# A change to a kernel

A Trainium2 kernel in Tile for eight cores. Each change is traced through the code before it is run; then its result is given, and at the end why.

## The inputs

From the reference program:

~~~python
kernel_name = 'mk_adaln_d1_jaxref_r8_b87bcb'
_drawn_inputs = setup_float32
def setup_float32(seed: int=0):
    np.random.seed(seed)
    _w = jnp.asarray
    def _L0_attn_setup():
        import jax, jax.numpy as jnp
        import numpy as np
        NHEAD = 8
        ATTN_EPS = 1e-06
        LN_EPS = 1e-05
        def _layernorm(y, g, b):
            mu = jnp.mean(y, axis=-1, keepdims=True)
            var = jnp.var(y, axis=-1, keepdims=True)
            return (y - mu) * jax.lax.rsqrt(var + LN_EPS) * g + b
        key = jax.random.key(0)
        ks = jax.random.split(key, 6)
        B, L, D = (2, 1024, 128)
        s = 1.0 / np.sqrt(D)
        return {'x': jax.random.normal(ks[0], (B, L, D), jnp.float32), 'Wq': jax.random.normal(ks[1], (D, D), jnp.float32) * s, 'Wm': jax.random.normal(ks[2], (D, D), jnp.float32) * s, 'W1': jax.random.normal(ks[3], (D, 2 * D), jnp.float32) * s, 'W2': jax.random.normal(ks[4], (2 * D, D), jnp.float32) * (1.0 / np.sqrt(2 * D)), 'g1': jnp.ones((D,), jnp.float32), 'b1': jnp.zeros((D,), jnp.float32), 'g2': jnp.ones((D,), jnp.float32), 'b2': jnp.zeros((D,), jnp.float32)}
    _L0_attn_in = _L0_attn_setup()
    def _L0_ffn_setup():
        import jax, jax.numpy as jnp
        import numpy as np
        key = jax.random.key(0)
        k0, k1, k2, k3 = jax.random.split(key, 4)
        B, S, D, F, E = (8, 256, 128, 256, 8)
        x = jax.random.normal(k0, (B, S, D), dtype=jnp.float32)
        Wg = jax.random.normal(k1, (D, E), dtype=jnp.float32) * 0.02
        W1 = jax.random.normal(k2, (E, D, F), dtype=jnp.float32) * 0.02
        W2 = jax.random.normal(k3, (E, F, D), dtype=jnp.float32) * 0.02
        return {'x': x, 'Wg': Wg, 'W1': W1, 'W2': W2}
    _L0_ffn_in = _L0_ffn_setup()
    _L0_c = _w((lambda *s: np.random.randn(*s).astype(np.float32) * 0.05)(2, 128))
    _L0_wmod = _w((lambda *s: np.random.randn(*s).astype(np.float32) * 0.05)(128, 6 * 128) * 128 ** (-0.5))
    _d = {'L0_attn_x': _L0_attn_in['x'], 'L0_attn_Wq': _L0_attn_in['Wq'], 'L0_attn_Wm': _L0_attn_in['Wm'], 'L0_attn_W1': _L0_attn_in['W1'], 'L0_attn_W2': _L0_attn_in['W2'], 'L0_attn_g1': _L0_attn_in['g1'], 'L0_attn_b1': _L0_attn_in['b1'], 'L0_attn_g2': _L0_attn_in['g2'], 'L0_attn_b2': _L0_attn_in['b2'], 'L0_ffn_Wg': _L0_ffn_in['Wg'], 'L0_ffn_W1': _L0_ffn_in['W1'], 'L0_ffn_W2': _L0_ffn_in['W2'], 'L0_c': _L0_c, 'L0_wmod': _L0_wmod}
    _x0 = _d['L0_attn_x']
    _d['L0_attn_x'] = jax.random.normal(jax.random.fold_in(jax.random.key(0), 1), (2, 2048, 128), dtype=_x0.dtype)
    del _x0
    return _d
def setup_float32(seed=0):
    import zlib
    import numpy as np
    out = dict(_drawn_inputs(seed))
    spreads = {'L0_attn_g1': (1.0, 0.2),
     'L0_attn_b1': (0.0, 0.334),
     'L0_attn_g2': (1.0, 0.2),
     'L0_attn_b2': (0.0, 0.332)}
    factors = {'L0_ffn_Wg': 8.0, 'L0_ffn_W1': 8.0, 'L0_ffn_W2': 8.0}
    for name, (base, spread) in spreads.items():
        noise = np.random.default_rng([zlib.crc32(name.encode()), seed]).standard_normal(out[name].shape)
        drawn = base * np.exp(spread * noise) if base else spread * noise
        out[name] = jnp.asarray(drawn.astype(out[name].dtype))
    for name, factor in factors.items():
        out[name] = (out[name] * factor).astype(out[name].dtype)
    return out
def setup_inputs():
    return {k: jnp.asarray(v).astype(jnp.bfloat16) for k, v in setup_float32(0).items()}
~~~

## The kernel

This version passes the check below.

~~~python
from concourse import mybir
import concourse.bass as bass
F32 = mybir.dt.float32
BF16 = mybir.dt.bfloat16
F16 = mybir.dt.float16
I32 = mybir.dt.int32
I16 = mybir.dt.int16
ALU = mybir.AluOpType
ACT = mybir.ActivationFunctionType
AX = mybir.AxisListType
ENG = mybir.EngineType
GROUPS = [list(range(8))]
SC = 2.0 ** -11
def input_shard_spec():
    return {"L0_attn_x": (None, ("core_a", "core_b", "hbm"), None)}
def kernel(tc, ins, outs):
    nc = tc.nc
    ins = {k: v[tuple(slice(None) for _ in v.shape)] for k, v in ins.items()}
    out = outs[0][:, :, :]
    with (
        tc.sbuf_pool(name="cst", bufs=1) as cst,
        tc.sbuf_pool(name="wrk", bufs=1) as wrk,
        nc.allow_low_precision(reason="16-bit operands of matmuls"),
        tc.manual_schedule(engines={ENG.PE, ENG.DVE, ENG.Activation, ENG.Pool, ENG.SP}),
    ):
        body(tc, nc, ins, out, cst, wrk)
def body(tc, nc, ins, out, cst, wrk):
    V, A, G, PE, SP = nc.vector, nc.scalar, nc.gpsimd, nc.tensor, nc.sync
    def sb(shape, dt, name):
        return wrk.tile(shape, dt, name=name, tag=name)
    def ct(shape, dt, name):
        return cst.tile(shape, dt, name=name, tag=name)
    pools = [tc.psum_pool(name="pa", bufs=1)]
    pp = [pools[0].__enter__()]
    def ps(tag, shape, dt, name):
        return pp[0].tile(shape, dt, name=name, tag=tag)
    def mm(o, l, r, start=True, stop=True, **kw):
        return PE.matmul(o, l, r, start=start, stop=stop, skip_group_check=True, **kw)
    kv_all = sb([128, 8, 66], F16, "kv_all")
    key_all = sb([128, 8, 4], F32, "key_all")
    thr_all = sb([128, 8, 1], F32, "thr_all")
    o_all = [sb([128, 8, 256], BF16, "o_all%d" % b) for b in range(2)]
    x = sb([128, 2, 2, 128], BF16, "x")
    SP.dma_start(out=x[:], in_=ins["L0_attn_x"].rearrange("b (p t) d -> p b t d", t=2))
    cT = sb([128, 2], BF16, "cT")
    A.dma_start(out=cT[:], in_=ins["L0_c"].rearrange("b d -> d b"))
    A.preload_act_table_set("natural_log_exp_and_others")
    wmod = sb([128, 768], BF16, "wmod")
    SP.dma_start(out=wmod[:], in_=ins["L0_wmod"])
    wq = sb([128, 128], BF16, "wq")
    SP.dma_start(out=wq[:], in_=ins["L0_attn_Wq"])
    wmw2 = sb([128, 3, 128], BF16, "wmw2")
    SP.dma_start(out=wmw2[:, 0, :], in_=ins["L0_attn_Wm"])
    SP.dma_start(out=wmw2[:, 1:3, :], in_=ins["L0_attn_W2"].rearrange("(p k) d -> p k d", k=2))
    w1 = sb([128, 256], BF16, "w1")
    SP.dma_start(out=w1[:], in_=ins["L0_attn_W1"])
    gbc = sb([128, 4], BF16, "gbc")
    for i, n in enumerate(["g1", "g2", "b1", "b2"]):
        SP.dma_start(out=gbc[:, i:i + 1], in_=ins["L0_attn_" + n].rearrange("(d o) -> d o", o=1))
    wg = sb([128, 8], BF16, "wg")
    SP.dma_start(out=wg[:], in_=ins["L0_ffn_Wg"])
    wf1 = sb([128, 8, 256], BF16, "wf1")
    SP.dma_start(out=wf1[:], in_=ins["L0_ffn_W1"].rearrange("e d f -> d e f"))
    wf2 = sb([128, 8, 2, 128], BF16, "wf2")
    SP.dma_start(out=wf2[:], in_=ins["L0_ffn_W2"].rearrange("e (p k) d -> p e k d", k=2))
    ones = ct([128, 512], F16, "ones")
    V.memset(ones[:, 0:128], 1.0)
    V.memset(ones[:, 128:512], 1.0)
    epsL = ct([128, 1], F32, "epsL")
    V.memset(epsL[:], 1e-6 * SC)
    onesD = ct([128, 1], F16, "onesD")
    V.memset(onesD[:], 1.0 / 128)
    vt = sb([128, 4, 4, 33], F16, "vt")
    V.memset(vt[:, :, :, 32:33], 1.0)
    c1024 = ct([32, 128], BF16, "c1024")
    V.memset(c1024[:], 1024.0)
    c64 = ct([32, 128], BF16, "c64")
    V.memset(c64[:], 64.0)
    oneb = ct([32, 128], BF16, "oneb")
    V.memset(oneb[:], 1.0)
    eps = ct([128, 1], F32, "eps")
    V.memset(eps[:], 1e-5)
    neg1 = ct([128, 1], F32, "neg1")
    V.memset(neg1[:], -1.0)
    ident = ct([128, 128], F16, "ident")
    G.affine_select(ident[:], ones[:, 0:128], [[-1, 128]], ALU.is_equal, 0.0, base=0, channel_multiplier=1)
    identb = ct([128, 128], BF16, "identb")
    G.tensor_copy(identb[:], ident[:])
    cmat = ct([128, 128], F16, "cmat")
    G.tensor_scalar(cmat[:], ident[:], -1.0 / 128, 1.0, ALU.add, ALU.mult)
    identE = ct([128, 128, 8], F16, "identE")
    G.tensor_copy(identE[:], ident[:].unsqueeze(2).to_broadcast([128, 128, 8]))
    maskh = ct([128, 8], F16, "maskh")
    mtmp = ct([128, 8], F16, "mtmp")
    G.affine_select(mtmp[:], ones[:, 0:8], [[-16, 8]], ALU.is_ge, 0.0, base=0, channel_multiplier=1)
    G.affine_select(maskh[:], mtmp[:], [[16, 8]], ALU.is_ge, 0.0, base=15, channel_multiplier=-1)
    mask = ct([128, 8, 16], F16, "mask")
    maskf = mask[:].rearrange("p h v -> p (h v)")
    G.tensor_copy(mask[:], maskh[:].unsqueeze(2).to_broadcast([128, 8, 16]))
    iot = ct([128, 32, 4], BF16, "iot")
    G.iota(iot[:], [[1, 32], [0, 4]], base=0, channel_multiplier=0, allow_small_or_imprecise_dtypes=True)
    L2 = ct([128, 2, 32], F16, "L2")
    l2t = ct([128, 2, 32], F16, "l2t")
    for i in range(2):
        G.affine_select(l2t[:, i, :], ones[:, 0:32], [[-4, 32]], ALU.is_ge, 0.0, base=-4 * i, channel_multiplier=1)
        G.affine_select(L2[:, i, :], l2t[:, i, :], [[4, 32]], ALU.is_ge, 0.0, base=3 + 4 * i, channel_multiplier=-1)
    L1 = ct([128, 32], F16, "L1")
    G.tensor_sub(L1[:], L2[:, 0, :], L2[:, 1, :])
    Lsh = L2[:, 1, :]
    bm = ct([128, 4], F16, "bm")
    V.reduce_max(bm[:], ident[:].rearrange("p (a j) -> p j a", j=4), axis=AX.X)
    tieC = ct([128, 8, 4], F32, "tieC")
    for e in range(8):
        G.memset(tieC[:, e, :], 1.0 - e * 2.0 ** -20)
    wscr, wtag = [None], ["B7"]
    def warm(n):
        for _ in range(n):
            if wscr[0] is None:
                wscr[0] = ps(wtag[0], [128, 512], F32, "wscr")
            mm(wscr[0][:], ones[:, 0:128], ones[:])
    warm(6)
    st = sb([128, 4, 6], F32, "st")
    mv = sb([128, 4, 2], F32, "mv")
    ec = sb([128, 2], F32, "ec")
    rc = sb([128, 2], F32, "rc")
    sil = sb([128, 2], BF16, "sil")
    lnv = sb([128, 4], F32, "lnv")
    rstd1 = sb([128, 4], F32, "rstd1")
    xt = x[:].rearrange("p b t d -> p (b t) d")
    A.activation(ec[:], cT[:], ACT.Exp, scale=-1.0)
    V.bn_stats(st[:, 0, :], xt[:, 0, :])
    V.bn_stats(st[:, 1, :], xt[:, 1, :])
    V.tensor_scalar_add(ec[:], ec[:], 1.0)
    V.bn_stats(st[:, 2, :], xt[:, 2, :])
    V.reciprocal(rc[:], ec[:])
    V.bn_stats(st[:, 3, :], xt[:, 3, :])
    V.tensor_mul(sil[:], cT[:], rc[:])
    for t in range(4):
        V.bn_aggr(mv[:, t, :], st[:, t, :])
    A.activation(lnv[:], mv[:, :, 1], ACT.Ln, bias=eps[:])
    A.activation(rstd1[:], lnv[:], ACT.Exp, scale=-0.5)
    modp = ps("B0", [128, 6, 2], F32, "modp")
    for j in range(6):
        mm(modp[:, j, :], wmod[:, j * 128:(j + 1) * 128], sil[:])
    qt = [ps("B%d" % (1 + b), [128, 256], F32, "qt%d" % b) for b in range(2)]
    qf = [ps("B%d" % (3 + b), [128, 256], F32, "qf%d" % b) for b in range(2)]
    for i in range(2):
        mm(qt[i][:], ones[0:1, 0:128], ones[0:1, 0:256], stop=False)
        mm(qf[i][:], ones[0:1, 0:128], ones[0:1, 0:256], stop=False)
    mod = sb([128, 6, 2], F32, "mod")
    cab = sb([128, 2, 2], F32, "cab")
    V.tensor_copy(mod[:], modp[:])
    V.tensor_scalar_add(cab[:], modp[:, 1:5:3, :], 1.0)
    nmr = sb([128, 4], F32, "nmr")
    V.scalar_tensor_tensor(nmr[:], mv[:, :, 0], -1.0, rstd1[:], ALU.mult, ALU.mult)
    xn = sb([128, 4, 128], F16, "xn")
    xtp = [ps("B%d" % (5 + b), [128, 256], F16, "xtp%d" % b) for b in range(2)]
    V.tensor_scalar(xn[:, 0, :], xt[:, 0, :], mv[:, 0, 0:1], rstd1[:, 0:1], ALU.subtract, ALU.mult)
    A.activation(xn[:, 2, :], xt[:, 2, :], ACT.Identity, bias=nmr[:, 2:3], scale=rstd1[:, 2:3])
    G.tensor_scalar(xn[:, 3, :], xt[:, 3, :], rstd1[:, 3:4], nmr[:, 3:4], ALU.mult, ALU.add)
    V.tensor_scalar(xn[:, 1, :], xt[:, 1, :], mv[:, 1, 0:1], rstd1[:, 1:2], ALU.subtract, ALU.mult)
    warm(1)
    for t in range(4):
        PE.transpose(xtp[t // 2][:, (t % 2) * 128:(t % 2 + 1) * 128], xn[:, t, :], ident[:])
    hT = sb([128, 512], F16, "hT")
    h0, h1 = slice(0, 256), slice(256, 512)
    hb = [h0, h1]
    V.tensor_scalar(hT[:, h0], xtp[0][:], cab[:, 0, 0:1], mod[:, 0, 0:1], ALU.mult, ALU.add)
    A.activation(hT[:, h1], xtp[1][:], ACT.Identity, bias=mod[:, 0, 1:2], scale=cab[:, 0, 1:2])
    gg = mod[:, 2:6:3, :]
    sg = sb([128, 2, 2], F32, "sg")
    G.tensor_scalar(sg[:], gg, 0.0, 2.0, ALU.is_ge, ALU.mult)
    G.tensor_scalar(sg[:], sg[:], -1.0, 1.0, ALU.add, ALU.mult)
    gs = sb([128, 2, 2], F32, "gs")
    G.tensor_mul(gs[:], gg, sg[:])
    G.tensor_scalar(gs[:], gs[:], 0.25, 1.0, ALU.max, ALU.mult)
    G.tensor_mul(gs[:], gs[:], sg[:])
    bsum = sb([128, 1], F32, "bsum")
    G.tensor_add(bsum[:], gbc[:, 2:3], gbc[:, 3:4])
    gcol = sb([128, 5, 2], F16, "gcol")
    for i in range(2):
        G.tensor_mul(gcol[:, i, :], gs[:, 0, :], gbc[:, i:i + 1].to_broadcast([128, 2]))
    G.tensor_mul(gcol[:, 2, :], gs[:, 0, :], bsum[:].to_broadcast([128, 2]))
    for t in range(4):
        mm(qt[t // 2][:, (t % 2) * 128:(t % 2 + 1) * 128], hT[:, t * 128:(t + 1) * 128], wq[:], start=False)
    for b in range(2):
        mm(qf[b][:], wq[:], hT[:, hb[b]], start=False)
    wTp = ps("B5", [128, 3, 128], BF16, "wTp")
    for i in range(3):
        PE.transpose(wTp[:, i, :], wmw2[:, i, :], identb[:])
    et = sb([128, 2, 512], F16, "et")
    kt = sb([128, 2, 512], F16, "kt")
    def vin(b):
        return vt[:, 2 * b:2 * b + 2, :, 0:32], qt[b][:].rearrange("p (t j v) -> p t j v", t=2, j=4)
    def feat(i, b):
        V.scalar_tensor_tensor(kt[:, i, hb[b]], et[:, i, hb[b]], 1.0, (qf if i else qt)[b][:], ALU.min, ALU.max)
    A.activation(et[:, 0, h0], qt[0][:], ACT.Exp, bias=neg1[:])
    o, i = vin(1)
    V.tensor_scalar_add(o, i, -1.0)
    A.activation(et[:, 0, h1], qt[1][:], ACT.Exp, bias=neg1[:])
    feat(0, 0)
    o, i = vin(0)
    A.activation(o, i, ACT.Identity, bias=neg1[:])
    feat(0, 1)
    kvp = ps("B0", [128, 2, 33], F32, "kvp")
    for b in (1, 0):
        for j in range(4):
            for t2 in range(2):
                t = b * 2 + t2
                mm(kvp[32 * j:32 * j + 32, b, :], kt[:, 0, t * 128 + 32 * j:t * 128 + 32 * j + 32], vt[:, t, j, :], start=(t2 == 0), stop=(t2 == 1), tile_position=(0, 32 * j))
    kv_mine = sb([128, 66], F16, "kv_mine")
    V.tensor_scalar_mul(kv_mine[:], kvp[:].rearrange("p b c -> p (b c)"), SC)
    with tc.collective(replica_groups=GROUPS, shared_outs=[kv_all[:], key_all[:], thr_all[:], o_all[0][:], o_all[1][:]], sems=5) as cc:
        cc.remote_dma_broadcast_einops(kv_all[:], kv_mine[:], remote_sem=cc.sems[0], repeat="R p f -> S p R f")
        cc.wait_inc(cc.sems[0], 16, acquire=[kv_all[:]])
        G.tensor_copy(gcol[:, 3, :], gs[:, 1, :])
        G.tensor_copy(gcol[:, 4, :], mod[:, 3, :])
        wgs = sb([128, 2, 8], F16, "wgs")
        G.tensor_mul(wgs[:], wg[:].unsqueeze(1).to_broadcast([128, 2, 8]), cab[:, 1, :].unsqueeze(2).to_broadcast([128, 2, 8]))
        wT = sb([128, 3, 128], BF16, "wT")
        A.copy(wT[:], wTp[:])
        A.activation(et[:, 1, h0], qf[0][:], ACT.Exp, bias=neg1[:])
        A.activation(et[:, 1, h1], qf[1][:], ACT.Exp, bias=neg1[:])
        dga = sb([128, 2, 128], F16, "dga")
        V.tensor_scalar(dga[:, 0, :], ident[:], gs[:, 0, 0:1], None, ALU.mult)
        feat(1, 0)
        V.tensor_scalar(dga[:, 1, :], ident[:], gs[:, 0, 1:2], None, ALU.mult)
        feat(1, 1)
        QF = kt[:, 1, :]
        rgb = sb([128, 2], F32, "rgb")
        V.reciprocal(rgb[:], gs[:, 1, :])
        rgb16 = sb([128, 2], F16, "rgb16")
        V.tensor_copy(rgb16[:], rgb[:])
        gbw = ps("B1", [128, 512], F32, "gbw")
        for i in range(2):
            for b in range(2):
                mm(gbw[:, (2 * i + b) * 128:(2 * i + b + 1) * 128], gcol[:, i, b:b + 1].to_broadcast([128, 128]), ident[:])
        wp1 = ps("B6", [128, 384], F32, "wp1")
        mm(wp1[:, 0:256], wT[:, 0, :], w1[:])
        mm(wp1[:, 256:384], wT[:, 0, :], cmat[:])
        wm1c = sb([128, 384], F16, "wm1c")
        A.copy(wm1c[:], wp1[:])
        wp2 = ps("B5", [128, 2, 128], F32, "wp2")
        for k in range(2):
            mm(wp2[:, k, :], wT[:, 1 + k, :], cmat[:])
        w2c = sb([128, 2, 128], F16, "w2c")
        A.copy(w2c[:], wp2[:])
        wmc = wm1c[:, 256:384]
        kvs = ps("B0", [128, 2, 33], F32, "kvs")
        for r in range(8):
            mm(kvs[:].rearrange("p b c -> p (b c)"), ident[:], kv_all[:, r, :], start=(r == 0), stop=(r == 7))
        wkv = sb([128, 2, 2, 128], F16, "wkv")
        mask4 = mask[:].rearrange("p (j h) v -> p j (h v)", j=4)
        den = [ps("B%d" % (3 + b), [128, 256], F32, "den%d" % b) for b in range(2)]
        msp = ps("B5", [128, 512], F32, "msp")
        for b in range(2):
            V.tensor_scalar(wkv[:, b, 0, :], maskf, kvs[:, b, 32:33], None, ALU.mult)
            mm(den[b][:], wkv[:, b, 0, :], QF[:, hb[b]])
        for b in range(2):
            V.tensor_mul(wkv[:, b, 1, :].rearrange("p (j c) -> p j c", j=4), kvs[:, b, 0:32].unsqueeze(1).to_broadcast([128, 4, 32]), mask4)
            mm(msp[:, hb[b]], wkv[:, b, 1, :], QF[:, hb[b]])
        gbb = ps("B2", [128, 512], F32, "gbb")
        for t in range(4):
            o = gbb[:, t * 128:(t + 1) * 128]
            mm(o, identb[:], xt[:, t, :], stop=False)
            mm(o, gcol[:, 2, t // 2:t // 2 + 1].to_broadcast([128, 128]), ident[:], start=False, stop=False)
            mm(o, hT[:, t * 128:(t + 1) * 128], dga[:, t // 2, :], start=False)
        lden = sb([128, 512], F32, "lden")
        zf = sb([128, 512], F16, "zf")
        base = sb([128, 4, 128], F32, "base")
        for b in range(2):
            A.activation(lden[:, hb[b]], den[b][:], ACT.Ln, bias=epsL[:])
            A.activation(zf[:, hb[b]], lden[:, hb[b]], ACT.Exp, scale=-1.0)
        A.copy(base[:], gbb[:].rearrange("p (t d) -> p t d", t=4))
        wmg = sb([128, 2, 128], F16, "wmg")
        w2g = sb([128, 2, 2, 128], F16, "w2g")
        V.tensor_mul(wmg[:], wmc.unsqueeze(1).to_broadcast([128, 2, 128]), gbw[:, 0:256].rearrange("p (b d) -> p b d", b=2))
        def mkw2g(k):
            V.tensor_mul(w2g[:, k, :, :], w2c[:, k, :].unsqueeze(1).to_broadcast([128, 2, 128]), gbw[:, 256:512].rearrange("p (b d) -> p b d", b=2))
        mkw2g(0)
        msgn = sb([128, 512], F16, "msgn")
        hid = sb([128, 2, 512], F16, "hid")
        hidp = [ps("B%d" % (6 - 3 * b), [128, 2, 256], F32, "hidp%d" % b) for b in range(2)]
        fc0 = ps("B4", [128, 512], F32, "fc0")
        ym = ps("B1", [128, 4, 128], F32, "ym")
        sq = sb([128, 2, 512], F16, "sq")
        rcon = ps("B0", [128, 4, 8], F32, "rcon")
        for b in range(2):
            mm(rcon[:, b, :], gcol[:, 4, b:b + 1].to_broadcast([128, 128]), wg[:])
        mm(rcon[:, 2:4, :].rearrange("p b e -> p (b e)"), cmat[:], wgs[:].rearrange("p b e -> p (b e)"))
        wgc = sb([128, 2, 8], F16, "wgc")
        lcon = sb([128, 2, 8], F32, "lcon")
        warm(2)
        for b in range(2):
            V.tensor_mul(msgn[:, hb[b]], msp[:, hb[b]], zf[:, hb[b]])
            for k in range(2):
                mm(hidp[b][:, k, :], wm1c[:, k:256:2], msgn[:, hb[b]])
            mm(fc0[:, hb[b]], wmc, msgn[:, hb[b]])
        A.activation(hid[:, :, h0], hidp[0][:], ACT.Relu)
        V.tensor_relu(hid[:, :, h1], hidp[1][:])
        mkw2g(1)
        A.activation(sq[:, 0, :], fc0[:], ACT.Square)
        for t in range(4):
            mm(ym[:, t, :], msgn[:, t * 128:(t + 1) * 128], wmg[:, t // 2, :])
        fc1 = ps("B5", [128, 512], F32, "fc1")
        mlp = ps("B2", [128, 4, 128], F32, "mlp")
        rr = sb([128, 2, 4], F32, "rr")
        lr = sb([128, 2, 4], F32, "lr")
        def var(i):
            vp = ps("B0", [128, 4], F32, "vp%d" % i)
            for t in range(4):
                mm(vp[:, t:t + 1], sq[:, i, t * 128:(t + 1) * 128], onesD[:])
            A.activation(lr[:, i, :], vp[:], ACT.Ln, bias=eps[:])
            A.activation(rr[:, i, :], lr[:, i, :], ACT.Exp, scale=-0.5)
        V.tensor_copy(wgc[:], rcon[:, 2:4, :])
        V.tensor_copy(lcon[:], rcon[:, 0:2, :])
        for b in range(2):
            for k in range(2):
                mm(fc1[:, hb[b]], w2c[:, k, :], hid[:, k, hb[b]], start=(k == 0), stop=(k == 1))
        var(0)
        A.activation(sq[:, 1, :], fc1[:], ACT.Square)
        for t in range(4):
            for k in range(2):
                mm(mlp[:, t, :], hid[:, k, t * 128:(t + 1) * 128], w2g[:, k, t // 2, :], start=(k == 0), stop=(k == 1))
        var(1)
        gbq = ps("B4", [128, 2, 2, 128], F32, "gbq")
        for b in range(2):
            mm(gbq[:, 0, b, :], gcol[:, 3, b:b + 1].to_broadcast([128, 128]), ident[:])
            mm(gbq[:, 1, b, :], rgb16[:, b:b + 1].to_broadcast([128, 128]), ident[:])
        gbr = sb([128, 2, 2, 128], F32, "gbr")
        A.copy(gbr[:], gbq[:])
        x1a = sb([128, 4, 128], F32, "x1a")
        x1 = sb([128, 4, 128], F16, "x1")
        st2 = sb([128, 4, 6], F32, "st2")
        mv2 = sb([128, 4, 2], F32, "mv2")
        x1Tp = [ps("B%d" % (6 - 3 * b), [128, 256], F16, "x1Tp%d" % b) for b in range(2)]
        x1T = sb([128, 512], F16, "x1T")
        for t in range(4):
            V.scalar_tensor_tensor(x1a[:, t, :], ym[:, t, :], rr[:, 0, t:t + 1], base[:, t, :], ALU.mult, ALU.add)
        for t in range(4):
            V.scalar_tensor_tensor(x1[:, t, :], mlp[:, t, :], rr[:, 1, t:t + 1], x1a[:, t, :], ALU.mult, ALU.add)
            PE.transpose(x1Tp[t // 2][:, (t % 2) * 128:(t % 2 + 1) * 128], x1[:, t, :], ident[:])
            if t:
                V.bn_stats(st2[:, t - 1, :], x1[:, t - 1, :])
            if t % 2 == 1:
                A.copy(x1T[:, hb[t // 2]], x1Tp[t // 2][:])
        V.bn_stats(st2[:, 3, :], x1[:, 3, :])
        for t in range(4):
            V.bn_aggr(mv2[:, t, :], st2[:, t, :])
        lgp = ps("B0", [128, 4, 8], F32, "lgp")
        for t in range(4):
            mm(lgp[:, t, :], x1T[:, t * 128:(t + 1) * 128], wgc[:, t // 2, :])
        lnv2 = sb([128, 4], F32, "lnv2")
        r2 = sb([128, 4], F32, "r2")
        A.activation(lnv2[:], mv2[:, :, 1], ACT.Ln, bias=eps[:])
        A.activation(r2[:], lnv2[:], ACT.Exp, scale=-0.5)
        lg = sb([128, 4, 8], F32, "lg")
        nmr2 = sb([128, 4], F32, "nmr2")
        xn2 = sb([128, 4, 128], F16, "xn2")
        V.scalar_tensor_tensor(nmr2[:], mv2[:, :, 0], -1.0, r2[:], ALU.mult, ALU.mult)
        V.tensor_mul(lg[:], lgp[:], r2[:].unsqueeze(2).to_broadcast([128, 4, 8]))
        G.tensor_scalar(xn2[:, 3, :], x1[:, 3, :], r2[:, 3:4], nmr2[:, 3:4], ALU.mult, ALU.add)
        A.activation(xn2[:, 2, :], x1[:, 2, :], ACT.Identity, bias=nmr2[:, 2:3], scale=r2[:, 2:3])
        V.tensor_add(lg[:].rearrange("p (b t) e -> p b t e", b=2), lg[:].rearrange("p (b t) e -> p b t e", b=2), lcon[:].unsqueeze(2).to_broadcast([128, 2, 2, 8]))
        mx = sb([128, 4], F32, "mx")
        V.reduce_max(mx[:], lg[:], axis=AX.X)
        V.tensor_sub(lg[:], lg[:], mx[:].unsqueeze(2).to_broadcast([128, 4, 8]))
        pe_ = sb([128, 4, 8], F32, "pe_")
        A.activation(pe_[:], lg[:], ACT.Exp)
        V.tensor_scalar(xn2[:, 0, :], x1[:, 0, :], mv2[:, 0, 0:1], r2[:, 0:1], ALU.subtract, ALU.mult)
        sm = sb([128, 4], F32, "sm")
        V.reduce_sum(sm[:], pe_[:], axis=AX.X)
        V.reciprocal(sm[:], sm[:])
        p = sb([128, 8, 4], F32, "p")
        V.tensor_mul(p[:].rearrange("p e t -> p t e"), pe_[:], sm[:].unsqueeze(2).to_broadcast([128, 4, 8]))
        V.tensor_scalar(xn2[:, 1, :], x1[:, 1, :], mv2[:, 1, 0:1], r2[:, 1:2], ALU.subtract, ALU.mult)
        A.preload_act_table_set("gelu_and_others")
        cc.remote_dma_broadcast_einops(key_all[:], p[:], remote_sem=cc.sems[1], rearrange="R p S f -> S p R f")
        cc.wait_inc(cc.sems[1], 16, acquire=[key_all[:]])
        warm(4)
        pools[0].__exit__(None, None, None)
        pools[0] = tc.psum_pool(name="pb", bufs=1, reuse_waits="tile")
        pp[0] = pools[0].__enter__()
        wscr[0], wtag[0] = None, "D"
        xtp2 = [ps("H%d" % b, [128, 256], F16, "xtq%d" % b) for b in range(2)]
        for t in (2, 3, 0, 1):
            PE.transpose(xtp2[t // 2][:, (t % 2) * 128:(t % 2 + 1) * 128], xn2[:, t, :], ident[:])
        h2T = sb([128, 512], F16, "h2T")
        V.tensor_scalar(h2T[:, h1], xtp2[1][:], cab[:, 1, 1:2], mod[:, 3, 1:2], ALU.mult, ALU.add)
        V.tensor_scalar(h2T[:, h0], xtp2[0][:], cab[:, 1, 0:1], mod[:, 3, 0:1], ALU.mult, ALU.add)
        pc = sb([128, 8, 4], F32, "pc")
        G.tensor_mul(pc[:], p[:], tieC[:])
        x1g = sb([128, 4, 128], F16, "x1g")
        for b in range(2):
            G.tensor_mul(x1g[:, 2 * b:2 * b + 2, :], x1[:, 2 * b:2 * b + 2, :], gbr[:, 1, b, :].unsqueeze(1).to_broadcast([128, 2, 128]))
        hs = sb([128, 8, 4, 128], F16, "hs")
        gls = {}
        def ffn1(e):
            zp = ps("Z%d" % (e % 2), [128, 2, 512], F32, "zp%d" % e)
            for k in range(2):
                mm(zp[:, k, :], wf1[:, e, k:256:2], h2T[:])
            gls[e] = sb([128, 2, 512], F16, "gl%d" % e)
            A.activation(gls[e][:], zp[:], ACT.Gelu)
        def ffn2(e):
            hp = ps("H%d" % (e % 2), [128, 4, 128], F32, "hp%d" % e)
            for t in range(4):
                for k in range(2):
                    mm(hp[:, t, :], gls[e][:, k, t * 128:(t + 1) * 128], wf2[:, e, k, :], start=(k == 0), stop=(k == 1))
            return hp
        def evac(e, hp, eng):
            if eng is A:
                A.copy(hs[:, e, :, :], hp[:])
            else:
                V.tensor_copy(hs[:, e, :, :], hp[:])
        bits = key_all[:].rearrange("p r t -> p (r t)").bitcast(I32)
        dig = sb([128, 2, 2, 32], I32, "dig")
        k1i = sb([128, 32], I32, "k1i")
        k64 = sb([128, 32], F32, "k64")
        dg = [sb([128, 2, 32], BF16, "dg%d" % i) for i in range(2)]
        def digits1():
            for i in range(2):
                V.tensor_scalar(dig[:, 0, i, :], bits, 25 - 5 * i, 31, ALU.logical_shift_right, ALU.bitwise_and)
            V.tensor_copy(dg[0][:], dig[:, 0, :, :])
        def digits2pre():
            for i in range(2):
                V.tensor_scalar(dig[:, 1, i, :], bits, 15 - 5 * i, 31, ALU.logical_shift_right, ALU.bitwise_and)
            V.tensor_scalar(k1i[:], bits, 20, None, ALU.logical_shift_right)
            V.tensor_scalar(k64[:], k1i[:], 64.0, 64.0, ALU.mult, ALU.add)
        ge = [[sb([128, 8, 128], BF16, "ge%d%d" % (i, j)) for j in range(2)] for i in range(2)]
        def compare(i):
            for h in range(2):
                g = slice(4 * h, 4 * h + 4)
                for j in range(2):
                    d = dg[i][:, j, :].rearrange("p (g j) -> p g j", j=4)[:, g, :]
                    o = ge[i][j][:, g, :].rearrange("p g (a j) -> p g a j", j=4)
                    V.tensor_tensor(o, d.unsqueeze(2).to_broadcast([128, 4, 32, 4]), iot[:].unsqueeze(1).to_broadcast([128, 4, 32, 4]), ALU.is_ge)
        def count(i):
            cp = ps("S", [128, 128], F32, "cp%d" % i)
            for g in range(8):
                mm(cp[:], ge[i][0][:, g, :], ge[i][1][:, g, :], start=(g == 0), stop=(g == 7))
            return cp
        cnt = [sb([32, 1], BF16, "cnt%d" % i) for i in range(2)]
        def fold(i, cp):
            cm = sb([128, 32, 4], F16, "cm%d" % i)
            V.tensor_mul(cm[:], cp[:].rearrange("p (b j) -> p b j", j=4), bm[:].unsqueeze(1).to_broadcast([128, 32, 4]))
            nn = ps("S", [32, 32], F32, "nn%d" % i)
            for j in range(4):
                mm(nn[:], L1[:], cm[:, :, j], start=(j == 0), stop=False)
                mm(nn[:], Lsh, cm[:, 0, j:j + 1].to_broadcast([128, 32]), start=False, stop=(j == 3))
            return nn
        def bump(i, nn):
            ind = sb([32, 32], F32, "ind%d" % i)
            V.tensor_scalar(ind[:], nn[:], 512.0, 0.0, ALU.is_ge, ALU.add, accum_out=cnt[i][:])
        ki = sb([128, 8, 4], I32, "ki")
        kf = sb([128, 8, 4], F32, "kf")
        ffn1(0)
        digits1()
        compare(0)
        digits2pre()
        ffn1(1)
        cp = count(0)
        hp0 = ffn2(0)
        nn = fold(0, cp)
        ffn1(2)
        evac(0, hp0, V)
        bump(0, nn)
        n64 = ps("S", [128, 1], F32, "n64")
        mm(n64[:], c64[:], cnt[0][:])
        V.scalar_tensor_tensor(dg[1][:], k64[:].unsqueeze(1).to_broadcast([128, 2, 32]), n64[:], dig[:, 1, :, :], ALU.subtract, ALU.add)
        hp1 = ffn2(1)
        compare(1)
        ffn1(3)
        cp = count(1)
        evac(1, hp1, V)
        hp2 = ffn2(2)
        nn = fold(1, cp)
        evac(2, hp2, A)
        ffn1(4)
        bump(1, nn)
        thr = ps("S", [128, 1], F32, "thr")
        mm(thr[:], c1024[:], cnt[0][:], stop=False)
        mm(thr[:], oneb[:], cnt[1][:], start=False)
        thm = sb([128, 1], F32, "thm")
        V.tensor_scalar_add(thm[:], thr[:], -1025.0)
        cc.remote_dma_broadcast_einops(thr_all[:], thm[:], remote_sem=cc.sems[2], repeat="R p c -> S p R c")
        cc.wait_inc(cc.sems[2], 16, acquire=[thr_all[:]])
        V.tensor_scalar(ki[:], p[:].bitcast(I32), 10, None, ALU.logical_shift_right)
        V.tensor_copy(kf[:], ki[:])
        hp3 = ffn2(3)
        evac(3, hp3, V)
        ffn1(5)
        hp4 = ffn2(4)
        evac(4, hp4, V)
        ffn1(6)
        hp5 = ffn2(5)
        evac(5, hp5, A)
        ffn1(7)
        hp6 = ffn2(6)
        evac(6, hp6, V)
        score = sb([128, 8, 4], F32, "score")
        V.tensor_tensor(score[:], kf[:], thr_all[:].to_broadcast([128, 8, 4]), ALU.is_ge)
        V.scalar_tensor_tensor(score[:], score[:], 2.0 ** -100, pc[:], ALU.add, ALU.mult)
        sx = sb([128, 4], F32, "sx")
        V.reduce_max(sx[:], score[:].rearrange("p e t -> p t e"), axis=AX.X)
        gate16 = sb([128, 4, 8], F16, "gate16")
        for t in range(4):
            V.scalar_tensor_tensor(gate16[:, t, :], score[:, :, t], sx[:, t:t + 1], p[:, :, t], ALU.is_equal, ALU.mult)
        hp7 = ffn2(7)
        evac(7, hp7, A)
        dgt = [sb([128, 128, 8], F16, "dgt%d" % t) for t in range(4)]
        for t in range(4):
            V.tensor_mul(dgt[t][:], identE[:], gate16[:, t, :].unsqueeze(1).to_broadcast([128, 128, 8]))
            if t % 2 == 0:
                op = ps("Z%d" % (t // 2), [128, 2, 128], F32, "op%d" % t)
            o = op[:, t % 2, :]
            mm(o, ident[:], x1g[:, t, :], stop=False)
            for e in range(8):
                mm(o, dgt[t][:, :, e], hs[:, e, t, :], start=False, stop=(e == 7))
            if t % 2 == 1:
                b = t // 2
                ob_ = sb([128, 256], BF16, "ob_%d" % b)
                V.tensor_mul(ob_[:].rearrange("p (t d) -> p t d", t=2), op[:], gbr[:, 0, b, :].unsqueeze(1).to_broadcast([128, 2, 128]))
                cc.remote_dma_broadcast_einops(o_all[b][:], ob_[:], remote_sem=cc.sems[3 + b], repeat="R p f -> S p R f")
                cc.wait_inc(cc.sems[3 + b], 16, acquire=[o_all[b][:]])
                SP.dma_start(out=out[b].rearrange("(r p t) d -> p r (t d)", r=8, t=2), in_=o_all[b][:])
    pools[0].__exit__(None, None, None)
~~~

## The check

Each version is built for the chip and then run in the instruction-level simulator with its race detector on. The run must end, and the outputs must be finite and agree with the reference within bounds. A version can fail by a data race, a semaphore race, a deadlock, NaN or inf, wrong values, a read of memory that it has not written, or a refusal by the build. The simulator fills memory that was never written with NaN and refuses most reads of bytes that still belong to an earlier tile. Tile gives a tile its slot at its first write; tiles of one tag take their slots in the order in which the code first writes them, while other ready work may be reordered; a deadlock over slots is found when the kernel is built.

## Change 1, to the kernel above

~~~diff
--- before.py
+++ after.py
@@ -1,5 +1,5 @@
 from concourse import mybir
-import concourse.bass as bass
+from concourse.libnrt import PhysicalAddress, get_dma_mask_from_physical, logical_to_physical_core_id
 F32 = mybir.dt.float32
 BF16 = mybir.dt.bfloat16
 F16 = mybir.dt.float16
@@ -507,6 +507,7 @@
             V.scalar_tensor_tensor(gate16[:, t, :], score[:, :, t], sx[:, t:t + 1], p[:, :, t], ALU.is_equal, ALU.mult)
         hp7 = ffn2(7)
         evac(7, hp7, A)
+        obs = []
         dgt = [sb([128, 128, 8], F16, "dgt%d" % t) for t in range(4)]
         for t in range(4):
             V.tensor_mul(dgt[t][:], identE[:], gate16[:, t, :].unsqueeze(1).to_broadcast([128, 128, 8]))
@@ -520,7 +521,19 @@
                 b = t // 2
                 ob_ = sb([128, 256], BF16, "ob_%d" % b)
                 V.tensor_mul(ob_[:].rearrange("p (t d) -> p t d", t=2), op[:], gbr[:, 0, b, :].unsqueeze(1).to_broadcast([128, 2, 128]))
-                cc.remote_dma_broadcast_einops(o_all[b][:], ob_[:], remote_sem=cc.sems[3 + b], repeat="R p f -> S p R f")
-                cc.wait_inc(cc.sems[3 + b], 16, acquire=[o_all[b][:]])
-                SP.dma_start(out=out[b].rearrange("(r p t) d -> p r (t d)", r=8, t=2), in_=o_all[b][:])
+                obs.append(ob_)
+        for arm in tc.SwitchCoreId([ENG.Pool], n=128):
+            rank = arm.logical % 8
+            root = logical_to_physical_core_id(arm.logical - rank, 0)
+            to = PhysicalAddress.from_phys(root)
+            mask = get_dma_mask_from_physical(arm.pa.phys, root)
+            for b in range(2):
+                cc.remote_dma(o_all[b][:, rank, :], obs[b][:], remote_sem=cc.sems[3 + b], pid=to.pnc, routing_id=to.rid, dma_engine_mask=mask)
+            if rank == 0:
+                peers = [logical_to_physical_core_id(arm.logical + r, 0) for r in range(8)]
+                n = sum(get_dma_mask_from_physical(q, root).bit_count() for q in peers)
+                for b in range(2):
+                    cc.wait_inc(cc.sems[3 + b], n, acquire=[o_all[b][:]])
+        for b in range(2):
+            SP.dma_start(out=out[b].rearrange("(r p t) d -> p r (t d)", r=8, t=2), in_=o_all[b][:])
     pools[0].__exit__(None, None, None)
~~~

### Trace

1. The hunks, in order.
 - Import hunk: `import concourse.bass as bass` goes. `PhysicalAddress`, `get_dma_mask_from_physical` and `logical_to_physical_core_id` come in.
 - `obs = []`: a Python list, no memory.
 - Tail of the `t` loop: the broadcast, the `wait_inc` of 16 and the store are removed. `obs.append(ob_)` stays in their place.
 - After the loop: a `SwitchCoreId` over Pool with 128 arms. Each arm issues two `remote_dma` into `o_all[b][:, rank, :]` on `cc.sems[3 + b]`; only the arms with `rank == 0` wait.
 - After the switch: two SP stores from `o_all[b]`, outside any condition on rank.

2. Import. Does a remaining line use `bass`? The body uses `mybir`, the local names `V, A, G, PE, SP`, `tc`, `nc` and `cc`. No `bass.` expression is left, so removing the name is harmless.

3. Lifetime of `ob_`. Does b=1 overwrite what b=0 must still send? `sb([128, 256], BF16, "ob_%d" % b)` uses tags `ob_0` and `ob_1`, so these are two tiles in two slots. At t=0 nothing is appended; at t=1 `obs[0]` is written from `op1`'s accumulator; at t=2 the tile in Z1 opens; at t=3 `obs[1]` is written. Each `V.tensor_mul` writes all 256 columns: `op` is [128, 2, 128] and the `gbr` broadcast is [128, 2, 128]. Both tiles are full before the switch. No new tag or growth in space arises.

4. PSUM in the tail. `op` alternates by `Z%d" % (t // 2)`, so t=0,1 use Z0 and t=2,3 use Z1. The sends left the loop, but the matmuls and the evacuations are as before. No bank access is added.

5. Shape and address of the send. The destination `o_all[b][:, rank, :]` has 128 partitions by 256 BF16, that is 512 bytes at byte offset 512·rank in a row of 4096 bytes. The source `obs[b][:]` is [128, 256] BF16. For rank 0 the offset is 0, for rank 3 it is 1536, and for rank 7 it is 3584, ending at 4096. Eight senders cover the root's tile without overlap. Both operands are in SBUF, with equal dtypes, so neither a PSUM access nor a cast arises.

6. Which core receives? `root = logical_to_physical_core_id(arm.logical - rank, 0)`. For arm 0, rank is 0 and root is core 0. For arm 3, rank is 3 and root is core 0. For arm 7, root is core 0 again. Arm 8 has rank 0 and would be the root of another group. `pid=to.pnc, routing_id=to.rid` both come from `root`. So in the group of eight every send, including the root's own, lands on logical core 0. No send names core 1 to 7 as its target.

7. Counting on the root. The old wait was 16 for eight senders, which fits two engine increments per sender. The new wait is `n = sum(get_dma_mask_from_physical(q, root).bit_count() for q in peers)` over r = 0..7. The sender passes `mask = get_dma_mask_from_physical(arm.pa.phys, root)`, the same function of source and root. If each engine in the mask posts one increment, the total is exactly `n`, however many bits each mask has. The Trainium skill's DMA page describes participating engines each posting +1 after their data and says only the full count means all data landed; the root waits for that full count. How `remote_dma` posts for a given mask is not printed. On the printed lines the sum agrees with the senders.

8. Can two waits be met by each other's increments? b=0 uses `cc.sems[3]`, b=1 uses `cc.sems[4]`; sems 0, 1 and 2 served the kv, key and thr exchanges. `sems=5` covers indices 0 to 4. Each of the two is used once per core. No mixing of increments is found.

9. Hang? The sends of an arm come before its wait, and a sender's arm has no `wait_inc` unless `rank == 0`. Root: sends b=0, sends b=1, waits sem 3, waits sem 4. Arms 1 to 7: send twice and leave. All eight sends reach the root without needing the root's waits to pass, so there is no cycle.

10. Root store. `SP.dma_start(... in_=o_all[b][:])` follows a Pool arm with `acquire=[o_all[b][:]]`. Tile tracks the acquire as an access to the tile, so the SP read has a predecessor in arm 0. On the root the order is: eight increments, Pool wait, end of switch, SP store. The root's 4096 bytes per partition are all written. Its output is the right one.

11. Stores on ranks 1 to 7. Who writes `o_all[b]` there before `SP.dma_start(out=out[b]..., in_=o_all[b][:])`? All mentions of `o_all` are: the creation `sb([128, 8, 256], BF16, ...)`, the list `shared_outs`, the `remote_dma` destination, the `acquire` and the store. The creation writes nothing, and no memset or copy touches it. `shared_outs` declares a remote target. The destination resolves to core 0 by step 6, even though the code names the local `o_all`. The arm of rank 3, for example, moves its 512 bytes per partition into core 0's SBUF and leaves core 3's own `o_all[0]` untouched.

12. What that read returns. `if rank == 0:` guards the wait only; the two SP stores are outside the switch and run on all eight cores. In the old version `repeat="R p f -> S p R f"` sent every core's part to every core, and each core waited for 16. Now cores 1 to 7 store 2 × 128 × 2048 elements that no instruction wrote. The tag of `o_all` is its own and `bufs=1`, so no earlier tile owns the bytes; they hold the NaN fill. DMA copies them unchanged into `out[0]` and `out[1]`.

13. Does this reach the check? Each core's code writes its own `out` in full, as the replicated store in the old version did. No printed line says that only rank 0's output is compared. The check wants outputs finite; NaN in seven cores' outputs fails that. If only core 0 were compared and the stray reads ignored, the version would pass. The same event could be reported as a read of unwritten bytes, but nothing in `o_all`'s slot belongs to an earlier tile, so the fill is what surfaces.

14. Weighing. Imports, shapes, PSUM, counts and wait order close. The open fault is in steps 11 and 12: on every schedule, ranks 1 to 7 store an `o_all` that nobody filled. The forecast is NaN in an output, with a pass left possible only if rank 0's output alone counts.

Verdict before the run: it produces NaN or inf (chance of passing: 36 in 100).

### Result

The version read memory that it had not written, or went out of bounds.

~~~text
concourse.bass_interp.WorkerFailure: Worker process crashed during simulation: 2 (exit code 1), 4 (exit code 1), 5 (exit code 1), 6 (exit code 1), 7 (exit code 1), 8 (exit code 1)
Worker 2 raised RuntimeError: Attempt to read data for sbuf tensor o_all0_108 (id: 9) accessed memory that's uninitialized
(The other workers' errors are in this exception's `raised`, and on stderr.)
~~~

## Trying a fix

Steps 11 and 12 found this: worker 2's unwritten `o_all0_108` is `o_all[0]`, read by the unconditional SP store; six workers are listed, likely non-root cores. Only the root has the data, so both stores belong under `rank == 0`, and SP must join the switch.

~~~diff
--- before.py
+++ after.py
@@ -523,5 +523,5 @@
                 V.tensor_mul(ob_[:].rearrange("p (t d) -> p t d", t=2), op[:], gbr[:, 0, b, :].unsqueeze(1).to_broadcast([128, 2, 128]))
                 obs.append(ob_)
-        for arm in tc.SwitchCoreId([ENG.Pool], n=128):
+        for arm in tc.SwitchCoreId([ENG.Pool, ENG.SP], n=128):
             rank = arm.logical % 8
             root = logical_to_physical_core_id(arm.logical - rank, 0)
@@ -535,5 +535,4 @@
                 for b in range(2):
                     cc.wait_inc(cc.sems[3 + b], n, acquire=[o_all[b][:]])
-        for b in range(2):
-            SP.dma_start(out=out[b].rearrange("(r p t) d -> p r (t d)", r=8, t=2), in_=o_all[b][:])
+                    SP.dma_start(out=out[b].rearrange("(r p t) d -> p r (t d)", r=8, t=2), in_=o_all[b][:])
     pools[0].__exit__(None, None, None)
~~~

Only the root now reads `o_all`, and each store waits inside its arm for the count `n` of the eight sends. No tile or semaphore is added. Two risks remain: the other seven cores leave `out` unwritten, which fails if their outputs are compared, and SP enters a 128-arm switch. The count from the masks is also unproven. A pass is somewhat more likely than not. Chance of passing: 66 in 100.

The patched version passed the check.

The run confirms that a store on rank 0 alone satisfies the check, and the forecast's risk over the seven unwritten outputs did not come true; the patched version was not run on a chip. It cures the fault and gives up the stores of `out` on ranks 1 to 7. "SP must join the switch" holds only while SP issues the store: Pool, already in the switch, could issue it (not run).

## Why change 1 failed

The simulator refuses a DMA store's read of SBUF that no write has reached, as the message shows. `cc.wait_inc` fills nothing: it makes later accesses to the acquired buffer wait for a count. Before the change, `repeat="R p f -> S p R f"` pushed each part to every core, and that protected the same store.

On a chip the seven cores would copy stale bytes into `out`. Whether anyone uses those outputs is not printed, so harm is unclear (not run).

The trace in hindsight. The forecast was not right in form: it named NaN in an output, but the read itself was refused. The cause was reached, in steps 11 and 12.

Step 12's "DMA copies them unchanged" is false: the simulator stopped at the read.

Step 9, "waits sem 3, waits sem 4", and step 10, "Pool wait", are false: these `wait_inc` calls hold no engine, and the SP read takes the wait. Step 10's "eight increments" is unsupported: there are eight sends per semaphore, and the count is `n`.

Step 3 misnames a tile in "`op1`'s accumulator": `ps` runs only for even `t`, so `obs[0]` is written from `op0`. Nothing turns on it.

Step 13 guessed that all cores' outputs count, in "NaN in seven cores' outputs fails that". The patched version has no store of `out` on ranks 1 to 7 and passes, so the check does not need one there. The step's "so the fill is what surfaces" is false too: the read was refused before any fill reached `out`. Step 14's "a pass left possible only if rank 0's output alone counts" falls with it, since the refused read fails the run whichever outputs are compared.

Step 7 left the per-mask increment open; the patched version keeps the same `n` and passes.

To carry over. When a broadcast to all cores becomes a gather to one root, check that every later reader of the gathered buffer runs only on cores whose own copy is written, here the root, since a declared wait, padded at the join, does not fill the other cores' copies.
